# A change to a kernel

A Trainium2 kernel in raw Bass. Each change is traced through the code before it is run; then its result is given, and at the end why.

## The inputs

The reference program's inputs, by name, type and shape:

~~~text
x: float32 [8, 256, 256]
cond_2048: float32 [8, 512]
mask_BxSx1_fk1: float32 [8, 256, 1]
L0_cond_ln_g: float32 [256]
L0_cond_ln_b: float32 [256]
L0_cond_ada_w: float32 [768, 512]
L0_cond_ada_b: float32 [768]
L0_cond_in_proj_w: float32 [1024, 256]
L0_cond_conv_w: float32 [512, 4]
L0_cond_conv_b: float32 [512]
L0_cond_x_proj_w: float32 [96, 512]
L0_cond_dt_proj_w: float32 [512, 64]
L0_cond_dt_proj_b: float32 [512]
L0_cond_A_log: float32 [512, 16]
L0_cond_D_param: float32 [512]
L0_cond_out_proj_w: float32 [256, 512]
L1_cond_ln_w: float32 [256]
L1_cond_ln_b: float32 [256]
L1_cond_Wq: float32 [256, 256]
L1_cond_bq: float32 [256]
L1_cond_Wk: float32 [256, 256]
L1_cond_bk: float32 [256]
L1_cond_Wv: float32 [256, 256]
L1_cond_bv: float32 [256]
L1_cond_W_emb: float32 [512, 512]
L1_cond_b_emb: float32 [512]
L1_cond_ln2_w: float32 [256]
L1_cond_ln2_b: float32 [256]
L1_cond_W_out: float32 [256, 256]
L1_cond_b_out: float32 [256]
~~~

## The kernel

This version passes the check below. Parts that the changes do not touch are left out, as marked.

~~~python
from contextlib import ExitStack
import concourse.bass as bass
from concourse import mybir
F32 = mybir.dt.float32
BF16 = mybir.dt.bfloat16
ALU = mybir.AluOpType
ACT = mybir.ActivationFunctionType
AX = mybir.AxisListType
P = 128
NB, T, D, DI, N = 8, 256, 256, 512, 16
RANK, TAPS, HEADS = 64, 4, 8
DH = D // HEADS
KC = 512 // P
KD = D // P
DC = DI // P
TC = T // P
NQ = 4
UPC = N // NQ
U = DC * UPC
PAD = TAPS - 1
# ... lines 21 to 35 stand in the diff
    _at += _n
NPAR = _at
FIRST, LAST = -24, NB * U + 27
# ... lines 39 to 50 stand in the diff
        def sb(name, shape):
            return ctx.enter_context(nc.sbuf_tensor(name, shape, F32))
        def sbb(name, shape):
            return ctx.enter_context(nc.sbuf_tensor(name, shape, BF16))
        def ps(name, shape):
            return ctx.enter_context(nc.psum_tensor(name, shape, F32))
        def sem(name):
            return ctx.enter_context(nc.semaphore(name))
        par = sb("par", [P, NPAR])
        ident = sb("ident", [P, P])
        blockmask = sb("blockmask", [P, P])
        cT = sb("cT", [P, KC, NB])
        win = sb("win", [P, KD, 2 * DI])
        wxp = sb("wxp", [P, DC, RANK + 2 * N])
        wdt = sb("wdt", [ONES_ROW + 1, DI])
        wo = sb("wo", [P, DC, D])
        wqkvo = sb("wqkvo", [P, 4, KD, D])
        diagW = sb("diagW", [P, DC * TAPS, P])
# ... lines 69 to 76 stand in the diff
        m1s, m1b = sb("m1s", [P, KD, NB]), sb("m1b", [P, KD, NB])
        Aneg = sb("Aneg", [P, DC * N])
        mhalf = sb("mhalf", [P, TC])
        xg = sb("xg", [P, XBUF, TC, D])
        st0, mv0 = sb("st0", [P, TC, 6]), sb("mv0", [P, TC, 2])
        ve0, rs0, nb0 = sb("ve0", [P, TC]), sb("rs0", [P, TC]), sb("nb0", [P, TC])
# ... lines 83 to 97 stand in the diff
        x1 = sb("x1", [P, 2, TC, D])
        st1, mv1 = sb("st1", [P, TC, 6]), sb("mv1", [P, TC, 2])
# ... lines 100 to 106 stand in the diff
        vm = sb("vm", [P, TC, D])
        qT, kT = xT, xh
        att = sb("att", [P, KD, P])
# ... lines 110 to 125 stand in the diff
        s_ld_emb = sem("ld_emb")
        s_ld_win2 = sem("ld_win2")
# ... lines 128 to 134 stand in the diff
        s_sc_ready = sem("sc_ready")
# ... lines 136 to 139 left out
        s_emb_mm = sem("emb_mm")
        s_emb_ready = sem("emb_ready")
        s_m0_ready = sem("m0_ready")
        s_gate8_ready = sem("gate8_ready")
        s_gate_stored = sem("gate_stored")
# ... lines 145 to 155 left out
        s_zraw_ready = sem("zraw_ready")
        s_conv_mm = sem("conv_mm")
        s_uraw_ready = sem("uraw_ready")
        s_u_ready = sem("u_ready")
        s_z_ready = sem("z_ready")
# ... lines 161 to 167 stand in the diff
        s_vexp_ready = sem("vexp_ready")
        s_vln_ready = sem("vln_ready")
        s_dt_sum = sem("dt_sum")
        s_dtu_ready = sem("dtu_ready")
        s_dt_ready = sem("dt_ready")
        s_dtuT_mm = sem("dtuT_mm")
# ... lines 174 to 184 stand in the diff
        s_x1_ready = sem("x1_ready")
# ... lines 186 to 196 left out
        s_qe_ready = sem("qe_ready")
# ... lines 198 to 204 stand in the diff
        s_qT_ready = sem("qT_ready")
# ... lines 206 to 210 left out
        s_att_ready = sem("att_ready")
        s_y_mm = sem("y_mm")
        s_yq_ready = sem("yq_ready")
# ... lines 214 to 219 left out
        s_o_mm = sem("o_mm")
# ... lines 221 to 226 stand in the diff
            s, e = COLS[name]
            return par[:, s + lo:(e if hi is None else s + hi)]
        def xz_bank(b, h):
# ... lines 230 to 235 stand in the diff
        @block.sync
        def _(sp):
            def load_x(b):
                if b >= XBUF:
# ... lines 240 to 257 stand in the diff
                    sp.wait_ge(s_gated, b - 1)
                sp.dma_start(gate[:, b % 2, :], gate_dram[b].unsqueeze(0).to_broadcast([P, D])).then_inc(
                    gate_loaded[b % 2], 16)
            def store(b):
                sp.wait_ge(s_fin_ready, b + 1)
# ... lines 263 to 265 left out
            sp.dma_start(cT[:, :, :], a["cT"].rearrange("(k p) b -> p k b", p=P)).then_inc(s_ld_par, 16)
            sp.dma_start(par[:, :], a["par"]).then_inc(s_ld_par, 16)
            load_x(0)
            load_seg(adaT[:, :, 0], a["ada_wT"], 0, D, s_ld_ada)
            load_seg(adaT[:, :, 1], a["ada_wT"], D, D, s_ld_ada)
# ... lines 271 to 277 stand in the diff
            sp.dma_start(wxp[:, :, :], a["xp_wT"].rearrange("(k p) e -> p k e", p=P)).then_inc(s_ld_w, 16)
# ... lines 279 to 302 stand in the diff
                    load_x(b + 2)
                if b + 1 < NB and b >= 1:
                    load_gate(b + 1)
            sp.wait_ge(s_out_stored, 16 * NB)
        @block.gpsimd
        def _(pool):
# ... lines 309 to 344 left out
            def rstd0(b):
# ... lines 346 to 348 left out
            def softplus_sum(b, h):
                pool.wait_ge(s_vln_ready, 2 * b + h + 1)
                half = slice(2 * h, 2 * h + 2)
# ... lines 352 to 358 stand in the diff
            def softplus_0(b):
# ... lines 360 to 383 stand in the diff
                nc.gpsimd.tensor_tensor(x1[:, b % 2], x1[:, b % 2], xg[:, b % XBUF], ALU.add).then_inc(s_x1_ready, 1)
            def rstd1(b):
# ... lines 386 to 388 left out
            def rstd2(b):
# ... lines 390 to 410 stand in the diff
        @block.scalar
        def _(act):
            def setup():
                act.wait_ge(s_ld_par, 32)
                nc.scalar.activation(cT[:, :, :], cT[:, :, :], ACT.Silu).then_inc(s_sc_ready, 1)
# ... lines 416 to 425 left out
            def modulated(b):
# ... lines 427 to 429 left out
                for k in range(KD):
                    nc.scalar.activation(xnT[:, k, :], PX[:, k, :], ACT.Identity, bias=m0b[:, k, b:b + 1],
                                         scale=m0s[:, k, b:b + 1]).then_inc(s_xn_ready, 1)
            def copy_x(b, h):
                act.wait_ge(s_xz_mm, 4 * b + h + 1)
# ... lines 435 to 469 stand in the diff
                act.wait_ge(s_dt_mm, 2 * b + h + 1)
                if b >= 2:
                    act.wait_ge(s_da_ready, U * (b - 1))
                    act.wait_ge(s_dt_ready, 2 * (b - 1))
                nc.scalar.activation(dt[:, b % 2, half], PX[:, :, :], ACT.Relu).then_inc(s_vpos_ready, 1)
                act.wait_ge(s_conv_mm, 2 * b + 2)
                nc.scalar.activation(vln[:, half], PX[:, :, :], ACT.Abs).then_inc(s_vabs_ready, 1)
                act.wait_ge(s_vabs_ready, 2 * b + h + 1)
                nc.scalar.activation(vln[:, half], vln[:, half], ACT.Exp, scale=-1.0).then_inc(s_vexp_ready, 1)
                act.wait_ge(s_vexp_ready, 2 * b + h + 1)
                nc.scalar.activation(vln[:, half], vln[:, half], ACT.Ln, bias=1.0).then_inc(s_vln_ready, 1)
# ... lines 481 to 487 stand in the diff
                g, dc, q = U * b + i, i // UPC, i % UPC
                if i % (U // 2) == 0:
# ... lines 490 to 502 stand in the diff
                    act.wait_ge(s_yT_mm, b)
                normalize(xh, x1[:, b % 2], rs1, nb1, s_xh_ready)
            def normalize2(b):
# ... lines 506 to 508 left out
            def norm1(b):
# ... lines 510 to 534 left out
            def silu_h(b):
                act.wait_ge(s_yT_mm, b + 1)
                act.wait_ge(s_emb_ready, 1 + 3 * KD)
                for k in range(KD):
                    nc.scalar.activation(xT[:, k, :], PZ[:, k, :], ACT.Silu, bias=m1b[:, k, b:b + 1],
                                         scale=m1s[:, k, b:b + 1]).then_inc(s_hT_ready, 1)
            def copy_x_0(b):
# ... lines 542 to 547 stand in the diff
                copy_u(b, 1)
# ... lines 549 to 564 left out
            for g in range(FIRST, LAST):
                if 0 <= g < NB * U:
                    decays(g // U, g % U)
# ... lines 568 to 575 stand in the diff
                if (g + 9) % U == 0 and 0 <= (g + 9) // U < NB + 3:
                    silus((g + 9) // U)
        @block.vector
        def _(dve):
            V = nc.vector
# ... lines 581 to 586 left out
            def stats0(b):
                dve.wait_ge(x_loaded[b % XBUF], 16 * (b // XBUF + 1))
# ... lines 589 to 591 left out
                stats(b, xg[:, b % XBUF], st0, mv0, s_st0_ready)
# ... lines 593 to 617 stand in the diff
                if b >= 2:
                    dve.wait_ge(s_out_stored, 16 * (b - 1))
                V.tensor_tensor(x1[:, b % 2], PY[:, :, :], gate[:, b % 2, :].unsqueeze(1).to_broadcast([P, TC, D]),
                                ALU.mult).then_inc(s_gated, 1)
            def stats1(b):
# ... lines 623 to 626 left out
            def max_qk(b):
# ... lines 628 to 632 left out
                V.tensor_reduce(kmax[:, :], PZ[:, :, :], AX.X, ALU.max, negate=True).then_inc(s_kmax_ready, 1)
                dve.wait_ge(s_qmax_ready, b + 1)
# ... lines 635 to 658 stand in the diff
                                rq[:, :, :].rearrange("p c h -> p (c h)").unsqueeze(2).to_broadcast(
                                    [P, TC * HEADS, DH]), ALU.mult).then_inc(s_yq_ready, 1)
            def stats2(b):
                dve.wait_ge(s_yq_ready, b + 1)
# ... lines 663 to 673 left out
                V.tensor_tensor(mods[:, 0:2 * KD, :], pm, over_batches(pcol("ada_b")), ALU.add).then_inc(s_mod_ready, 1)
# ... lines 675 to 682 left out
            def setup_rows():
# ... lines 684 to 698 left out
                V.tensor_copy(rows3[low:SPLIT, :], split_f[low:SPLIT]).then_inc(s_rows_ready, 1)
                dve.wait_ge(s_rows_ready, 1)
# ... lines 701 to 707 stand in the diff
                V.tensor_tensor(mods[:, 2 * KD:4 * KD, :], pm, over_batches(pcol("emb_b")),
                                ALU.add).then_inc(s_emb_ready, 1)
# ... lines 710 to 717 left out
            for g in range(FIRST, LAST):
                for dc in range(DC):
                    b = due(g, UPC * dc + UPC + LAG)
                    if b is not None:
# ... lines 722 to 728 stand in the diff
                        step(b)
# ... lines 730 to 738 left out
        def _(pe):
# ... lines 740 to 773 left out
            def in_proj(b, h):
# ... lines 775 to 783 left out
                elif h == 2:
# ... lines 785 to 800 stand in the diff
                elif b >= 1:
                    pe.wait_ge(s_uraw_ready, 2 * b + 1)
# ... lines 803 to 811 stand in the diff
                if b >= 1:
                    pe.wait_ge(s_z_ready, 2 * b + 1)
                if b == 0:
                    pe.wait_ge(s_ld_w, 48)
                for k in range(DC):
# ... lines 817 to 823 stand in the diff
                if h == 0:
                    pe.wait_ge(s_xdbl_ready, b + 1)
                    pe.wait_ge(s_BT_ready, b + 1)
                else:
                    pe.wait_ge(s_vabs_ready, 2 * b + 1)
                for e in range(2):
                    lo = P * (2 * h + e)
                    ins = M(PX[:, e, :], wdt[:, lo:lo + P], xdbl[:, :], start=True, stop=True)
                ins.then_inc(s_dt_mm, 1)
            def transpose_dtu(b, h):
# ... lines 834 to 836 left out
                else:
# ... lines 838 to 886 stand in the diff
                                stop=(k == DC - 1))
                ins.then_inc(s_out_mm, 1)
# ... lines 889 to 918 left out
            def transpose_qk(b):
                pe.wait_ge(s_qe_ready, b + 1)
                pe.wait_ge(s_ke_ready, KD * (b + 1))
                transposes(PZ, qe).then_inc(s_qT_mm, 1)
                pe.wait_ge(s_v_ready, TC * (b + 1))
                transposes(PY, ke).then_inc(s_kT_mm, 1)
# ... lines 925 to 930 stand in the diff
                                start=(c == 0), stop=(c == TC - 1))
                ins.then_inc(s_att_mm, 1)
            def q_times_att(b):
                pe.wait_ge(s_att_ready, KD * (b + 1))
                for c in range(TC):
                    for h in range(KD):
                        ins = M(PY[:, c, P * h:P * h + P], qT[:, h, P * c:P * c + P], att[:, h, :], start=True,
                                stop=True)
                ins.then_inc(s_y_mm, 1)
# ... lines 940 to 962 left out
            def transpose_dtu_0(b):
# ... lines 964 to 980 stand in the diff
                        step(b)
                if g == 0:
                    setup_emb()
def kernel(x, cond_2048, mask_BxSx1_fk1, L0_cond_ln_g, L0_cond_ln_b, L0_cond_ada_w, L0_cond_ada_b, L0_cond_in_proj_w,
# ... lines 985 to 991 left out
    def cols(v):
        v = np.asarray(v)
# ... lines 994 to 1000 stand in the diff
    heads = np.arange(P) // DH
    arrays = {
        "x": x, "cT": np.asarray(cond_2048).T, "par": par, "ident": np.eye(P, dtype=np.float32),
        "blockmask": (heads[:, None] == heads[None, :]).astype(np.float32), "ada_wT": np.asarray(L0_cond_ada_w).T,
# ... lines 1005 to 1011 stand in the diff
    nc = bacc.Bacc("TRN2", target_bir_lowering=False, num_devices=1)
    aps = {k: nc.dram_tensor(f"in_{k}", v.shape, mybir.dt.from_np(v.dtype), kind="ExternalInput").ap()
# ... lines 1014 to 1018 left out
~~~

## The check

Each version is built for the chip and then run in the instruction-level simulator with its race detector on. The run must end, and the outputs must be finite and agree with the reference within bounds. A version can fail by a data race, a semaphore race, a deadlock, NaN or inf, wrong values, a read of memory that it has not written, or a refusal by the build. The simulator fills memory that was never written with NaN and refuses most reads of bytes that still belong to an earlier tile.

## Change 1, to the kernel above

~~~diff
--- before.py
+++ after.py
@@ -21,15 +21,17 @@
 EPS = 1e-5
 BIG = 1e37
 MASKED = 1e6
-XBUF, HBUF, ABUF = 3, 4, 4
-LAG = 3
+XBUF, HBUF, ABUF = 3, 5, 1
+LAG = 2
+PE_QUARTERS = (3,)
+BEHIND = 2
 THIRDS = (0, 64, 96)
 SPLIT = THIRDS[-1] + 1
 ONES_ROW = RANK + 2 * N
 NROWS = 4 * D + NB * T
 COLS = {}
 _at = 0
-for _name, _n in (("A_log", DC * N), ("conv_w", DC * TAPS), ("D_par", DC), ("ln_g", KD),
+for _name, _n in (("A_log", DC * N), ("conv_w", DC * TAPS), ("conv_b", DC), ("D_par", DC), ("ln_g", KD),
                   ("ln_b", KD), ("ada_b", 2 * KD), ("emb_b", 2 * KD), ("ln1_w", KD), ("ln1_b", KD), ("ln2_w", KD),
                   ("ln2_b", KD), ("mask", NB * TC)):
     COLS[_name] = (_at, _at + _n)
@@ -39,12 +41,20 @@
 def due(g, slot):
     b, at = divmod(g - slot, U)
     return b if at == 0 and 0 <= b < NB else None
-def by_dve(g):
-    return g % UPC == UPC - 1
+def by_pe(g):
+    return g % UPC in PE_QUARTERS
+def by_pool(g):
+    return by_pe(g)
+def pe_driven(g):
+    return sum(by_pe(i) for i in range(g))
+def pool_driven(g):
+    return g - pe_driven(g)
+def pe_unit(k):
+    return [g for g in range(NB * U) if by_pe(g)][k]
+def pool_units(g):
+    return sum(by_pool(i) for i in range(g))
 def dve_units(g):
-    return sum(by_dve(i) for i in range(g))
-def pool_units(g):
-    return g - dve_units(g)
+    return g - pool_units(g)
 def build(nc, a, out):
     ctx = ExitStack()
     with ctx:
@@ -69,8 +79,7 @@
         diagD = sb("diagD", [P, DC, P])
         ones3 = sbb("ones3", [SPLIT, T])
         rows3 = sbb("rows3", [SPLIT, NROWS])
-        misc = sb("misc", [ONES_ROW + 1, 2 * D])
-        gb8, gate8 = misc[0:NB, 0:D], misc[0:NB, D:2 * D]
+        gb8, gate8 = sb("gb8", [NB, D]), sb("gate8", [NB, D])
         gate = sb("gate", [P, 2, D])
         mods = sb("mods", [P, 4 * KD, NB])
         m0s, m0b = sb("m0s", [P, KD, NB]), sb("m0b", [P, KD, NB])
@@ -83,15 +92,16 @@
         xhat = sb("xhat", [P, TC, D])
         xnT = xhat
         u = sb("u", [P, 2, DC, T])
-        zs = sb("zs", [P, 2, DC, T])
+        zs = sb("zs", [P, 2, TC, DI])
         xdbl = sb("xdbl", [ONES_ROW + 1, T])
-        BT = sb("BT", [P, 2, TC, N])
+        BT = sb("BT", [P, 2, TC, NQ])
         conv = sb("conv", [P, DC, PAD + T])
         vln = conv[:, :, PAD:]
-        dt = sb("dt", [P, 2, DC, T])
+        dt, dtu = sb("dt", [P, 2, DC, T]), sb("dtu", [P, 2, DC, T])
         dtuT = sb("dtuT", [P, 2, TC, DI])
-        diagB = sb("diagB", [P, 2, TC, N, P])
-        CR = sb("CR", [P, 2, N, T])
+        diagB = sb("diagB", [P, 2, TC, NQ, P])
+        Br = sb("Br", [P, 2, N - NQ * len(PE_QUARTERS), T])
+        Cr = sb("Cr", [P, 2, N, T])
         da = sb("da", [P, ABUF, NQ, T])
         hs = sb("hs", [P, HBUF, NQ, T])
         yg = sb("yg", [P, DC, T])
@@ -100,7 +110,7 @@
         ve1, rs1, nb1 = sb("ve1", [P, TC]), sb("rs1", [P, TC]), sb("nb1", [P, TC])
         xh = sb("xh", [P, TC, D])
         xT = sb("xT", [P, KD, T])
-        qmax, qsum, rq = sb("qmax", [P, TC, HEADS]), sb("qsum", [P, TC, HEADS]), sb("rq", [P, TC, HEADS])
+        qmax, rq = sb("qmax", [P, TC, HEADS]), sb("rq", [P, TC, HEADS])
         qe = sb("qe", [P, TC, D])
         kmax, ksum, rk = sb("kmax", [P, KD]), sb("ksum", [P, KD]), sb("rk", [P, KD])
         ke = sb("ke", [P, KD, T])
@@ -110,16 +120,16 @@
         yq = qe
         st2, mv2 = sb("st2", [P, TC, 6]), sb("mv2", [P, TC, 2])
         ve2, rs2, nb2 = sb("ve2", [P, TC]), sb("rs2", [P, TC]), sb("nb2", [P, TC])
-        c_dram = nc.dram_tensor("c_rows", (2, N, T), F32, kind="Internal").ap()
+        bc_dram = nc.dram_tensor("bc_rows", (2, 2 * N, T), F32, kind="Internal").ap()
         gate_dram = nc.dram_tensor("gate_rows", (NB, D), F32, kind="Internal").ap()
         ring = ps("ring", [P, 2, NQ, T])
-        YT = ps("YT", [P, 2, T])
+        YT = ps("YT", [P, TC, P])
         PX = ps("PX", [P, 2, T])
         PY = ps("PY", [P, 2, T])
         PZ = ps("PZ", [P, 2, T])
         split_f = hs[0:SPLIT, 0:3].rearrange("p s n t -> p (s n t)")
-        adaT = CR[:, 1, 0:3 * KC, :].rearrange("p (k s) e -> p k s e", k=KC)
-        embT = diagB[:, 1].rearrange("p c n e -> p (c n e)")[:, 0:2 * KC * D].rearrange("p (k s e) -> p k s e", k=KC, s=2)
+        adaT = Cr[:, 1, 0:3 * KC, :].rearrange("p (k s) e -> p k s e", k=KC)
+        embT = Br[:, 1, 0:2 * KC, :].rearrange("p (k s) e -> p k s e", k=KC)
         s_ld_par = sem("ld_par")
         s_ld_ident = sem("ld_ident")
         s_ld_ada = sem("ld_ada")
@@ -128,7 +138,6 @@
         s_ld_win = sem("ld_win")
         s_ld_small = sem("ld_small")
         s_ld_w = sem("ld_w")
-        s_ld_convb = sem("ld_convb")
         s_ld_post = sem("ld_post")
         s_pool_const = sem("pool_const")
         s_diags = sem("diags")
@@ -161,7 +170,7 @@
         s_xp_mm = sem("xp_mm")
         s_xdbl_ready = sem("xdbl_ready")
         s_BT_ready = sem("BT_ready")
-        s_c_stored = sem("c_stored")
+        s_bc_stored = sem("bc_stored")
         s_dt_mm = sem("dt_mm")
         s_vpos_ready = sem("vpos_ready")
         s_vabs_ready = sem("vabs_ready")
@@ -174,11 +183,14 @@
         s_dtuT_ready = sem("dtuT_ready")
         s_diagB_ready = sem("diagB_ready")
         s_dbu_mm = sem("dbu_mm")
+        s_dbu_pool = sem("dbu_pool")
         s_da_ready = sem("da_ready")
         s_scan_done = sem("scan_done")
         s_hc_dve = sem("hc_dve")
         s_hc_pool = sem("hc_pool")
         s_y_acc = sem("y_acc")
+        s_ygT_ready = sem("ygT_ready")
+        s_yg_mm = sem("yg_mm")
         s_yg_ready = sem("yg_ready")
         s_out_mm = sem("out_mm")
         s_gated = sem("gated")
@@ -198,7 +210,7 @@
         s_kmax_ready = sem("kmax_ready")
         s_ke_ready = sem("ke_ready")
         s_v_ready = sem("v_ready")
-        s_qrec_step = sem("qrec_step")
+        s_qrec_ready = sem("qrec_ready")
         s_krec_ready = sem("krec_ready")
         s_qT_mm = sem("qT_mm")
         s_kT_mm = sem("kT_mm")
@@ -221,6 +233,7 @@
         s_fin_ready = sem("fin_ready")
         x_loaded = [sem(f"x_loaded{i}") for i in range(XBUF)]
         gate_loaded = [sem(f"gate_loaded{i}") for i in range(2)]
+        b_loaded = [[sem(f"b_loaded{i}_{q}") for q in range(UPC - len(PE_QUARTERS))] for i in range(2)]
         c_loaded = [[sem(f"c_loaded{i}_{q}") for q in range(UPC)] for i in range(2)]
         s_out_stored = sem("out_stored")
         def pcol(name, lo=0, hi=None):
@@ -230,6 +243,8 @@
             return (PX, PY, PZ, ring[:, 1, 0:2, :])[h] if b == 0 else PX
         def conv_bank(b, h):
             return (PX, PY)[h] if b == 0 else PX
+        def flat(bank):
+            return bank.rearrange("p e t -> p (e t)")
         def over_batches(col):
             return col.unsqueeze(2).to_broadcast([P, col.shape[1], NB])
         block = ctx.enter_context(nc.Block())
@@ -240,18 +255,24 @@
                     sp.wait_ge(s_x1_ready, b - XBUF + 1)
                 sp.dma_start(xg[:, b % XBUF], a["x"][b].rearrange("(c p) d -> p c d", p=P)).then_inc(
                     x_loaded[b % XBUF], 16)
-            def broadcast_c(b):
+            def broadcast_bc(b):
                 if b >= 2:
+                    sp.wait_ge(s_dbu_pool, pool_driven(U * (b - 1)))
                     sp.wait_ge(s_hc_dve, dve_units(U * (b - 1)))
                     sp.wait_ge(s_hc_pool, pool_units(U * (b - 1)))
                 if b == 1:
                     sp.wait_ge(s_emb_mm, 2)
                 sp.wait_ge(s_xdbl_ready, b + 1)
-                sp.dma_start(c_dram[b % 2], xdbl[RANK + N:RANK + 2 * N, :]).then_inc(s_c_stored, 16)
-                sp.wait_ge(s_c_stored, 16 * (b + 1))
+                sp.dma_start(bc_dram[b % 2], xdbl[RANK:RANK + 2 * N, :]).then_inc(s_bc_stored, 16)
+                sp.wait_ge(s_bc_stored, 16 * (b + 1))
                 for q in range(UPC):
-                    sp.dma_start(CR[:, b % 2, NQ * q:NQ * q + NQ],
-                                 c_dram[b % 2, NQ * q:NQ * q + NQ].unsqueeze(0).to_broadcast([P, NQ, T])).then_inc(
+                    states = slice(NQ * q, NQ * q + NQ)
+                    if q not in PE_QUARTERS:
+                        sp.dma_start(Br[:, b % 2, states],
+                                     bc_dram[b % 2, states].unsqueeze(0).to_broadcast([P, NQ, T])).then_inc(
+                                         b_loaded[b % 2][q], 16)
+                    sp.dma_start(Cr[:, b % 2, states],
+                                 bc_dram[b % 2, N + NQ * q:N + NQ * q + NQ].unsqueeze(0).to_broadcast([P, NQ, T])).then_inc(
                                      c_loaded[b % 2][q], 16)
             def load_gate(b):
                 if b >= 2:
@@ -271,7 +292,6 @@
             sp.dma_start(ident[:, :], a["ident"]).then_inc(s_ld_ident, 16)
             load_seg(win[:, :, 0:DI], a["in_wT"], 0, DI, s_ld_win)
             load_seg(win[:, :, DI:2 * DI], a["in_wT"], DI, DI, s_ld_win2)
-            sp.dma_start(misc[ONES_ROW:ONES_ROW + 1, :], a["conv_b"].unsqueeze(0)).then_inc(s_ld_convb, 16)
             sp.wait_ge(s_pool_const, 3)
             for p in THIRDS:
                 sp.dma_start(split_f[p:p + 1, :], a["rows"]).then_inc(s_ld_small, 16)
@@ -279,24 +299,24 @@
             sp.dma_start(wdt[0:RANK, :], a["dt_wT"]).then_inc(s_ld_w, 16)
             sp.dma_start(wdt[ONES_ROW:ONES_ROW + 1, :], a["dt_b"].unsqueeze(0)).then_inc(s_ld_w, 16)
             load_x(1)
-            sp.dma_start(gb8, a["ada_b"][2 * D:3 * D].unsqueeze(0).to_broadcast([NB, D])).then_inc(s_ld_emb, 16)
+            sp.dma_start(gb8[:, :], a["ada_b"][2 * D:3 * D].unsqueeze(0).to_broadcast([NB, D])).then_inc(s_ld_emb, 16)
             load_seg(adaT[:, :, 2], a["ada_wT"], 2 * D, D, s_ld_emb)
             load_seg(embT[:, :, 0], a["W_emb"], 0, D, s_ld_emb)
             load_seg(embT[:, :, 1], a["W_emb"], D, D, s_ld_emb)
-            broadcast_c(0)
+            broadcast_bc(0)
             sp.dma_start(wo[:, :, :], a["out_wT"].rearrange("(k p) e -> p k e", p=P)).then_inc(s_ld_post, 16)
             for i, w in enumerate(("Wq", "Wk", "Wv", "W_out")):
                 sp.dma_start(wqkvo[:, i], a[w].rearrange("(k p) e -> p k e", p=P)).then_inc(s_ld_post, 16)
             sp.dma_start(blockmask[:, :], a["blockmask"]).then_inc(s_ld_post, 16)
             load_x(2)
             sp.wait_ge(s_gate8_ready, 1)
-            sp.dma_start(gate_dram, gate8).then_inc(s_gate_stored, 16)
+            sp.dma_start(gate_dram, gate8[:, :]).then_inc(s_gate_stored, 16)
             sp.wait_ge(s_gate_stored, 16)
             load_gate(0)
             load_gate(1)
             for b in range(1, NB + 3):
                 if b < NB:
-                    broadcast_c(b)
+                    broadcast_bc(b)
                 if b >= 3:
                     store(b - 3)
                 if b + 2 < NB:
@@ -352,7 +372,10 @@
                 nc.gpsimd.tensor_tensor(dt[:, b % 2, half], dt[:, b % 2, half], vln[:, half], ALU.add).then_inc(
                     s_dt_sum, 1)
                 pool.wait_ge(s_dt_sum, 2 * b + h + 1)
-                nc.gpsimd.tensor_tensor(vln[:, half], dt[:, b % 2, half], u[:, b % 2, half],
+                if b >= 2:
+                    pool.wait_ge(s_dbu_pool, pool_driven(U * (b - 1)))
+                    pool.wait_ge(s_dtuT_mm, 2 * (b - 1))
+                nc.gpsimd.tensor_tensor(dtu[:, b % 2, half], dt[:, b % 2, half], u[:, b % 2, half],
                                         ALU.mult).then_inc(s_dtu_ready, 1)
                 pool.wait_ge(s_dtu_ready, 2 * b + h + 1)
                 nc.gpsimd.memset(dt[:, b % 2, half, 0:1], BIG).then_inc(s_dt_ready, 1)
@@ -360,24 +383,28 @@
                 softplus_sum(b, 0)
             def softplus_1(b):
                 softplus_sum(b, 1)
-            def diagonals(b, q):
-                if q == 0:
-                    pool.wait_ge(s_BT_ready, b + 1)
-                    if b == 1:
-                        pool.wait_ge(s_emb_mm, 2)
-                    if b >= 2:
-                        pool.wait_ge(s_dbu_mm, U * (b - 1))
+            def diagonals(b):
+                pool.wait_ge(s_BT_ready, b + 1)
+                if b >= 2:
+                    pool.wait_ge(s_dbu_mm, pe_driven(U * (b - 1)))
                 nc.gpsimd.tensor_tensor(
-                    diagB[:, b % 2, :, NQ * q:NQ * q + NQ, :],
-                    ident[:, :].unsqueeze(1).unsqueeze(1).to_broadcast([P, TC, NQ, P]),
-                    BT[:, b % 2, :, NQ * q:NQ * q + NQ].unsqueeze(3).to_broadcast([P, TC, NQ, P]),
-                    ALU.mult).then_inc(s_diagB_ready, 1)
+                    diagB[:, b % 2], ident[:, :].unsqueeze(1).unsqueeze(1).to_broadcast([P, TC, NQ, P]),
+                    BT[:, b % 2].unsqueeze(3).to_broadcast([P, TC, NQ, P]), ALU.mult).then_inc(s_diagB_ready, 1)
+            def inputs_of(b, i):
+                g, dc, q = U * b + i, i // UPC, i % UPC
+                if dc == 0:
+                    pool.wait_ge(b_loaded[b % 2][q], 16 * (b // 2 + 1))
+                if g >= HBUF:
+                    pool.wait_ge(s_y_acc, g - HBUF + 1)
+                nc.gpsimd.tensor_tensor(
+                    hs[:, g % HBUF], dtu[:, b % 2, dc, :].unsqueeze(1).to_broadcast([P, NQ, T]),
+                    Br[:, b % 2, NQ * q:NQ * q + NQ, :], ALU.mult).then_inc(s_dbu_pool, 1)
             def states_times_c(b, i):
                 g, q = U * b + i, i % UPC
                 pool.wait_ge(s_scan_done, g + 1)
                 if i < UPC:
                     pool.wait_ge(c_loaded[b % 2][q], 16 * (b // 2 + 1))
-                nc.gpsimd.tensor_tensor(hs[:, g % HBUF], hs[:, g % HBUF], CR[:, b % 2, NQ * q:NQ * q + NQ, :],
+                nc.gpsimd.tensor_tensor(hs[:, g % HBUF], hs[:, g % HBUF], Cr[:, b % 2, NQ * q:NQ * q + NQ, :],
                                         ALU.mult).then_inc(s_hc_pool, 1)
             def residual(b):
                 pool.wait_ge(s_gated, b + 1)
@@ -390,21 +417,15 @@
                 if b >= 1:
                     pool.wait_ge(s_yh_ready, TC * b)
                 rstd(s_st2_ready, b, mv2, ve2, rs2, nb2, s_ve2_ready, s_rs2_ready, s_nbp2)
-            def diagonals_0(b):
-                diagonals(b, 0)
-            def diagonals_1(b):
-                diagonals(b, 1)
-            def diagonals_2(b):
-                diagonals(b, 2)
-            def diagonals_3(b):
-                diagonals(b, 3)
             for g in range(FIRST, LAST):
-                if 0 <= g < NB * U and not by_dve(g):
-                    states_times_c(g // U, g % U)
+                if 0 <= g < NB * U and not by_pe(g):
+                    inputs_of(g // U, g % U)
+                if 0 <= g - BEHIND < NB * U and by_pool(g - BEHIND):
+                    states_times_c((g - BEHIND) // U, (g - BEHIND) % U)
                 if g == -20:
                     setup_diags()
-                for slot, step in ((-21, rstd0), (-7, softplus_0), (-6, diagonals_0), (-5, softplus_1), (-4, diagonals_1),
-                                   (-3, diagonals_2), (-2, diagonals_3), (21, residual), (22, rstd1), (33, rstd2)):
+                for slot, step in ((-21, rstd0), (-7, softplus_0), (-5, softplus_1), (-4, diagonals),
+                                   (21, residual), (23, rstd1), (33, rstd2)):
                     b = due(g, slot)
                     if b is not None:
                         step(b)
@@ -435,35 +456,38 @@
                 if b == 0:
                     act.wait_ge(s_pool_const, 9)
                 else:
-                    act.wait_ge(s_dtuT_mm, 2 * b)
+                    act.wait_ge(s_dt_sum, 2 * b)
                 nc.scalar.activation(vln[:, 2 * h:2 * h + 2, :], xz_bank(b, h)[:, :, :], ACT.Copy).then_inc(s_xin_ready, 1)
             def copy_u(b, h):
                 act.wait_ge(s_conv_mm, 2 * b + h + 1)
                 if b >= 2:
                     act.wait_ge(s_y_acc, U * (b - 2) + U - UPC + 1)
-                nc.scalar.activation(u[:, b % 2, 2 * h:2 * h + 2, :], conv_bank(b, h)[:, :, :], ACT.Copy).then_inc(
-                    s_uraw_ready, 1)
+                for e in range(2):
+                    dc = 2 * h + e
+                    ins = nc.scalar.activation(u[:, b % 2, dc, :], conv_bank(b, h)[:, e, :], ACT.Identity,
+                                               bias=pcol("conv_b", dc, dc + 1))
+                ins.then_inc(s_uraw_ready, 1)
             def copy_z(b):
                 act.wait_ge(s_xz_mm, 4 * b + 3)
                 if b >= 2:
-                    act.wait_ge(s_yg_ready, DC * (b - 1))
-                nc.scalar.activation(zs[:, b % 2, 0:2, :], xz_bank(b, 2)[:, :, :], ACT.Copy).then_inc(s_zraw_ready, 1)
+                    act.wait_ge(s_yg_mm, 2 * (b - 1))
+                nc.scalar.activation(zs[:, b % 2, 0, :], flat(xz_bank(b, 2)), ACT.Copy).then_inc(s_zraw_ready, 1)
             def silu_z(b):
                 act.wait_ge(s_xz_mm, 4 * b + 4)
-                nc.scalar.activation(zs[:, b % 2, 2:4, :], xz_bank(b, 3)[:, :, :], ACT.Silu).then_inc(s_z_ready, 1)
+                nc.scalar.activation(zs[:, b % 2, 1, :], flat(xz_bank(b, 3)), ACT.Silu).then_inc(s_z_ready, 1)
                 act.wait_ge(s_zraw_ready, b + 1)
-                nc.scalar.activation(zs[:, b % 2, 0:2, :], zs[:, b % 2, 0:2, :], ACT.Silu).then_inc(s_z_ready, 1)
+                nc.scalar.activation(zs[:, b % 2, 0, :], zs[:, b % 2, 0, :], ACT.Silu).then_inc(s_z_ready, 1)
             def silu_u(b):
                 act.wait_ge(s_uraw_ready, 2 * b + 2)
                 nc.scalar.activation(u[:, b % 2], u[:, b % 2], ACT.Silu).then_inc(s_u_ready, 1)
             def copy_xdbl(b):
                 act.wait_ge(s_xp_mm, b + 1)
                 if b >= 1:
-                    act.wait_ge(s_c_stored, 16 * b)
+                    act.wait_ge(s_bc_stored, 16 * b)
                 nc.scalar.activation(xdbl[0:ONES_ROW, :], PX[0:ONES_ROW, 0, :], ACT.Copy).then_inc(s_xdbl_ready, 1)
                 if b >= 2:
-                    act.wait_ge(s_diagB_ready, UPC * (b - 1))
-                nc.scalar.activation(BT[:, b % 2].rearrange("p c n -> p (c n)"), PX[:, 1, 0:TC * N],
+                    act.wait_ge(s_diagB_ready, b - 1)
+                nc.scalar.activation(BT[:, b % 2].rearrange("p c n -> p (c n)"), PX[:, 1, 0:TC * NQ],
                                      ACT.Copy).then_inc(s_BT_ready, 1)
             def softplus_parts(b, h):
                 half = slice(2 * h, 2 * h + 2)
@@ -481,7 +505,7 @@
             def copy_dtuT(b, h):
                 act.wait_ge(s_dtuT_mm, 2 * b + h + 1)
                 if b >= 2:
-                    act.wait_ge(s_dbu_mm, U * (b - 1))
+                    act.wait_ge(s_dbu_mm, pe_driven(U * (b - 1)))
                 nc.scalar.activation(dtuT[:, b % 2, :, 2 * P * h:2 * P * h + 2 * P], PX[:, :, :],
                                      ACT.Copy).then_inc(s_dtuT_ready, 1)
             def decays(b, i):
@@ -490,13 +514,28 @@
                     act.wait_ge(s_dt_ready, 2 * b + i // (U // 2) + 1)
                 if g == 0:
                     act.wait_ge(s_aneg_ready, 1)
-                if g >= ABUF:
-                    act.wait_ge(s_scan_done, g - ABUF + 1)
+                if by_pe(g):
+                    k = pe_driven(g)
+                    dst = da[:, k % ABUF]
+                    if k >= ABUF:
+                        act.wait_ge(s_scan_done, pe_unit(k - ABUF) + 1)
+                else:
+                    dst = ring[:, g % 2]
+                    if g >= 2 and by_pool(g - 2):
+                        act.wait_ge(s_scan_done, g - 1)
+                    elif g >= 2:
+                        act.wait_ge(s_hc_dve, dve_units(g - 1))
+                    else:
+                        act.wait_ge(s_z_ready, 2)
                 for j in range(NQ):
                     c = N * dc + NQ * q + j
-                    ins = nc.scalar.activation(da[:, g % ABUF, j, :], dt[:, b % 2, dc, :], ACT.Exp,
-                                               scale=Aneg[:, c:c + 1])
+                    ins = nc.scalar.activation(dst[:, j, :], dt[:, b % 2, dc, :], ACT.Exp, scale=Aneg[:, c:c + 1])
                 ins.then_inc(s_da_ready, 1)
+            def copy_yg(b, h):
+                act.wait_ge(s_yg_mm, 2 * b + h + 1)
+                if b >= 1:
+                    act.wait_ge(s_out_mm, b)
+                nc.scalar.activation(yg[:, 2 * h:2 * h + 2, :], PY[:, :, :], ACT.Copy).then_inc(s_yg_ready, 1)
             def normalize1(b):
                 act.wait_ge(s_rs1_ready, 2 * b + 2)
                 if b >= 1:
@@ -542,6 +581,10 @@
                 copy_x(b, 0)
             def copy_x_1(b):
                 copy_x(b, 1)
+            def copy_yg_0(b):
+                copy_yg(b, 0)
+            def copy_yg_1(b):
+                copy_yg(b, 1)
             def copy_u_0(b):
                 copy_u(b, 0)
             def copy_u_1(b):
@@ -568,8 +611,8 @@
                 for slot, step in ((-18, normalize0), (-17, modulated), (-16, copy_x_0), (-15, copy_x_1),
                                    (-14, copy_u_0), (-13, copy_u_1), (-11, copy_z), (-7, copy_xdbl),
                                    (-6, softplus_parts_0), (-5, softplus_parts_1), (-3, copy_dtuT_0), (-2, copy_dtuT_1),
-                                   (25, normalize1), (26, norm1), (29, exp_qk), (30, mask_v), (31, copy_qT),
-                                   (32, copy_kT), (36, normalize2)):
+                                   (18, copy_yg_0), (19, copy_yg_1), (25, normalize1), (26, norm1), (29, exp_qk),
+                                   (30, mask_v), (31, copy_qT), (32, copy_kT), (36, normalize2)):
                     b = due(g, slot)
                     if b is not None:
                         step(b)
@@ -593,25 +636,28 @@
             def scan_unit(b, i):
                 g, q = U * b + i, i % UPC
                 dve.wait_ge(s_da_ready, g + 1)
-                dve.wait_ge(s_dbu_mm, g + 1)
-                if g >= HBUF:
-                    dve.wait_ge(s_y_acc, g - HBUF + 1)
-                driven = ring[:, g % 2].rearrange("p n t -> p (n t)")
-                states = driven if by_dve(g) else hs[:, g % HBUF].rearrange("p n t -> p (n t)")
-                V.tensor_tensor_scan(states, da[:, g % ABUF].rearrange("p n t -> p (n t)"), driven, 0.0, ALU.mult,
-                                     ALU.add).then_inc(s_scan_done, 1)
-                if by_dve(g):
+                if by_pe(g):
+                    k = pe_driven(g)
+                    dve.wait_ge(s_dbu_mm, k + 1)
+                    if g >= HBUF:
+                        dve.wait_ge(s_y_acc, g - HBUF + 1)
+                    decays, driven = flat(da[:, k % ABUF]), flat(ring[:, g % 2])
+                else:
+                    dve.wait_ge(s_dbu_pool, pool_driven(g + 1))
+                    decays, driven = flat(ring[:, g % 2]), flat(hs[:, g % HBUF])
+                states = flat(hs[:, g % HBUF]) if by_pool(g) else flat(ring[:, g % 2])
+                V.tensor_tensor_scan(states, decays, driven, 0.0, ALU.mult, ALU.add).then_inc(s_scan_done, 1)
+                if not by_pool(g):
                     dve.wait_ge(s_scan_done, g + 1)
                     if i < UPC:
                         dve.wait_ge(c_loaded[b % 2][q], 16 * (b // 2 + 1))
-                    V.tensor_tensor(hs[:, g % HBUF], ring[:, g % 2], CR[:, b % 2, NQ * q:NQ * q + NQ, :],
+                    V.tensor_tensor(hs[:, g % HBUF], ring[:, g % 2], Cr[:, b % 2, NQ * q:NQ * q + NQ, :],
                                     ALU.mult).then_inc(s_hc_dve, 1)
             def gate_y(b, dc):
                 dve.wait_ge(s_y_acc, U * b + UPC * (dc + 1))
                 dve.wait_ge(s_z_ready, 2 * b + 2)
-                if b >= 1:
-                    dve.wait_ge(s_out_mm, b)
-                V.tensor_tensor(yg[:, dc, :], YT[:, 0, :], zs[:, b % 2, dc, :], ALU.mult).then_inc(s_yg_ready, 1)
+                z = zs[:, b % 2, :, P * dc:P * dc + P]
+                V.tensor_tensor(z, YT[:, :, :], z, ALU.mult).then_inc(s_ygT_ready, 1)
             def gate_x(b):
                 dve.wait_ge(s_out_mm, b + 1)
                 dve.wait_ge(gate_loaded[b % 2], 16 * (b // 2 + 1))
@@ -635,24 +681,19 @@
                 V.tensor_tensor(qe[:, :, :].rearrange("p c (h e) -> p (c h) e", h=HEADS), heads,
                                 qmax[:, :, :].rearrange("p c h -> p (c h)").unsqueeze(2).to_broadcast(
                                     [P, TC * HEADS, DH]), ALU.subtract).then_inc(s_qsub_ready, 1)
-            def sums_qk(b):
-                dve.wait_ge(s_qe_ready, b + 1)
-                V.tensor_reduce(qsum[:, :, :].rearrange("p c h -> p (c h)"),
-                                qe[:, :, :].rearrange("p c (h e) -> p (c h) e", h=HEADS), AX.X,
-                                ALU.add).then_inc(s_qrec_step, 1)
+            def sum_k(b):
                 dve.wait_ge(s_ke_ready, KD * (b + 1))
                 V.reciprocal(rk[:, :], ksum[:, :]).then_inc(s_krec_ready, 1)
-                dve.wait_ge(s_qrec_step, 2 * b + 1)
-                V.reciprocal(rq[:, :, :], qsum[:, :, :]).then_inc(s_qrec_step, 1)
             def head_blocks(b):
                 dve.wait_ge(s_att_mm, b + 1)
                 dve.wait_ge(s_krec_ready, b + 1)
                 for k in range(KD):
                     V.scalar_tensor_tensor(att[:, k, :], PZ[:, 0, P * k:P * k + P], rk[:, k:k + 1], blockmask[:, :],
                                            ALU.mult, ALU.mult).then_inc(s_att_ready, 1)
+                V.reciprocal(rq[:, :, :].rearrange("p c h -> p (c h)"), PZ[:, 1, 0:TC * HEADS]).then_inc(s_qrec_ready, 1)
             def normalize_q(b):
                 dve.wait_ge(s_y_mm, b + 1)
-                dve.wait_ge(s_qrec_step, 2 * b + 2)
+                dve.wait_ge(s_qrec_ready, b + 1)
                 dve.wait_ge(s_qT_mm, b + 1)
                 V.tensor_tensor(yq[:, :, :].rearrange("p c (h e) -> p (c h) e", h=HEADS),
                                 PY[:, :, :].rearrange("p c (h e) -> p (c h) e", h=HEADS),
@@ -701,7 +742,7 @@
             def setup_gate8():
                 dve.wait_ge(s_emb_mm, 1)
                 dve.wait_ge(s_ld_emb, 64)
-                V.tensor_tensor(gate8, PY[0:NB, 0, :], gb8, ALU.add).then_inc(s_gate8_ready, 1)
+                V.tensor_tensor(gate8[:, :], PY[0:NB, 0, :], gb8[:, :], ALU.add).then_inc(s_gate8_ready, 1)
             def add_emb_bias():
                 dve.wait_ge(s_emb_mm, 2)
                 pm = PZ[:, 0, 0:2 * KD * NB].rearrange("p (j b) -> p j b", b=NB)
@@ -722,7 +763,7 @@
                         gate_y(b, dc)
                 if 0 <= g < NB * U:
                     scan_unit(g // U, g % U)
-                for slot, step in ((-22, stats0), (20, gate_x), (22, stats1), (26, max_qk), (28, sums_qk),
+                for slot, step in ((-22, stats0), (21, gate_x), (22, stats1), (27, max_qk), (29, sum_k),
                                    (31, head_blocks), (32, normalize_q), (33, stats2), (40, finish)):
                     b = due(g, slot)
                     if b is not None:
@@ -785,16 +826,22 @@
                     pe.wait_ge(s_uraw_ready, 2 * b + 2)
                 elif h == 3:
                     pe.wait_ge(s_zraw_ready, b + 1)
-                for e in range(2):
-                    lo = P * (2 * h + e)
+                if h < 2:
+                    for e in range(2):
+                        lo = P * (2 * h + e)
+                        for k in range(KD):
+                            ins = M(xz_bank(b, h)[:, e, :], win[:, k, lo:lo + P], xnT[:, k, :], start=(k == 0),
+                                    stop=(k == KD - 1))
+                else:
+                    c = h - 2
                     for k in range(KD):
-                        ins = M(xz_bank(b, h)[:, e, :], win[:, k, lo:lo + P], xnT[:, k, :], start=(k == 0), stop=(k == KD - 1))
+                        ins = M(flat(xz_bank(b, h)), xnT[:, k, P * c:P * c + P], win[:, k, DI:2 * DI], start=(k == 0),
+                                stop=(k == KD - 1))
                 ins.then_inc(s_xz_mm, 1)
             def convolve(b, h):
                 pe.wait_ge(s_xin_ready, 2 * b + h + 1)
                 if b == 0 and h == 0:
                     pe.wait_ge(s_diags, 3)
-                    pe.wait_ge(s_ld_convb, 16)
                     pe.wait_ge(s_pool_const, 9)
                 elif b >= 1 and h == 0:
                     pe.wait_ge(s_xin_ready, 2 * b + 2)
@@ -803,9 +850,8 @@
                 for e in range(2):
                     dc = 2 * h + e
                     dst = conv_bank(b, h)[:, e, :]
-                    M(dst, misc[ONES_ROW:ONES_ROW + 1, P * dc:P * dc + P], xdbl[ONES_ROW:ONES_ROW + 1, :], start=True, stop=False)
                     for s in range(TAPS):
-                        ins = M(dst, diagW[:, TAPS * dc + s, :], conv[:, dc, s:s + T], start=False, stop=(s == TAPS - 1))
+                        ins = M(dst, diagW[:, TAPS * dc + s, :], conv[:, dc, s:s + T], start=(s == 0), stop=(s == TAPS - 1))
                 ins.then_inc(s_conv_mm, 1)
             def x_proj(b):
                 pe.wait_ge(s_u_ready, b + 1)
@@ -817,7 +863,8 @@
                     M(PX[0:RANK + 2 * N, 0, :], wxp[:, k, :], u[:, b % 2, k, :], start=(k == 0), stop=(k == DC - 1))
                 for c in range(TC):
                     for k in range(DC):
-                        ins = M(PX[:, 1, N * c:N * c + N], u[:, b % 2, k, P * c:P * c + P], wxp[:, k, RANK:RANK + N],
+                        ins = M(PX[:, 1, NQ * c:NQ * c + NQ], u[:, b % 2, k, P * c:P * c + P],
+                                wxp[:, k, RANK + NQ * PE_QUARTERS[0]:RANK + NQ * PE_QUARTERS[0] + NQ],
                                 start=(k == 0), stop=(k == DC - 1))
                 ins.then_inc(s_xp_mm, 1)
             def dt_proj(b, h):
@@ -838,49 +885,59 @@
                     pe.wait_ge(s_dtuT_ready, 2 * b + 1)
                 for c in range(TC):
                     for e in range(2):
-                        ins = nc.tensor.transpose(PX[:, c, P * e:P * e + P], vln[:, 2 * h + e, P * c:P * c + P], ident[:, :])
+                        ins = nc.tensor.transpose(PX[:, c, P * e:P * e + P], dtu[:, b % 2, 2 * h + e, P * c:P * c + P],
+                                                  ident[:, :])
                 ins.then_inc(s_dtuT_mm, 1)
             def drive(b, i):
-                g, dc, q = U * b + i, i // UPC, i % UPC
-                if i % (U // 2) == 0:
+                g, dc = U * b + i, i // UPC
+                if i % (U // 2) == UPC - 1:
                     pe.wait_ge(s_dtuT_ready, 2 * b + i // (U // 2) + 1)
                 if dc == 0:
-                    pe.wait_ge(s_diagB_ready, UPC * b + q + 1)
-                if g == 1:
-                    pe.wait_ge(s_z_ready, 1)
-                if g >= 2:
-                    if by_dve(g - 2):
-                        pe.wait_ge(s_hc_dve, dve_units(g - 1))
-                    else:
-                        pe.wait_ge(s_scan_done, g - 1)
+                    pe.wait_ge(s_diagB_ready, b + 1)
+                if by_pool(g - 2):
+                    pe.wait_ge(s_scan_done, g - 1)
+                else:
+                    pe.wait_ge(s_hc_dve, dve_units(g - 1))
                 for c in range(TC):
                     for j in range(0, NQ, 2):
                         ins = M(ring[:, g % 2, j:j + 2, P * c:P * c + P], dtuT[:, b % 2, c, P * dc:P * dc + P],
-                                diagB[:, b % 2, c, NQ * q + j:NQ * q + j + 2, :], start=True, stop=True,
-                                skip_group_check=True)
+                                diagB[:, b % 2, c, j:j + 2, :], start=True, stop=True, skip_group_check=True)
                 ins.then_inc(s_dbu_mm, 1)
             def sum_states(b, i):
                 g, dc, q = U * b + i, i // UPC, i % UPC
                 if q == 0:
                     if DC * b + dc >= 1:
-                        pe.wait_ge(s_yg_ready, DC * b + dc)
-                    M(YT[:, 0, :], diagD[:, dc, :], u[:, b % 2, dc, :], start=True, stop=False)
-                if by_dve(g):
+                        pe.wait_ge(s_ygT_ready, DC * b + dc)
+                    for c in range(TC):
+                        M(YT[:, c, :], u[:, b % 2, dc, P * c:P * c + P], diagD[:, dc, :], start=(c == 0), stop=False,
+                          skip_group_check=True)
+                if by_pool(g):
+                    pe.wait_ge(s_hc_pool, pool_units(g + 1))
+                else:
                     pe.wait_ge(s_hc_dve, dve_units(g + 1))
+                for j in range(NQ):
+                    for c in range(TC):
+                        ins = M(YT[:, c, :], hs[:, g % HBUF, j, P * c:P * c + P], ident[:, :], is_transpose=True,
+                                start=False, stop=(q == UPC - 1 and j == NQ - 1 and c == TC - 1), skip_group_check=True)
+                ins.then_inc(s_y_acc, 1)
+            def transpose_yg(b, h):
+                pe.wait_ge(s_ygT_ready, DC * b + 2 * h + 2)
+                if b == 0 and h == 0:
+                    pe.wait_ge(s_gate8_ready, 1)
+                elif h == 0:
+                    pe.wait_ge(s_yq_ready, b)
                 else:
-                    pe.wait_ge(s_hc_pool, pool_units(g + 1))
-                for j in range(NQ):
-                    ins = M(YT[:, 0, :], ident[:, :], hs[:, g % HBUF, j, :], start=False,
-                            stop=(q == UPC - 1 and j == NQ - 1))
-                ins.then_inc(s_y_acc, 1)
+                    pe.wait_ge(s_yg_ready, 2 * b + 1)
+                for e in range(2):
+                    for c in range(TC):
+                        lo = P * (2 * h + e)
+                        ins = nc.tensor.transpose(PY[:, e, P * c:P * c + P], zs[:, b % 2, c, lo:lo + P], ident[:, :])
+                ins.then_inc(s_yg_mm, 1)
             def out_proj(b):
                 if b == 0:
                     pe.wait_ge(s_ld_post, 16 * 6)
                     pe.wait_ge(s_rows_ready, 1)
-                    pe.wait_ge(s_gate8_ready, 1)
-                else:
-                    pe.wait_ge(s_yq_ready, b)
-                pe.wait_ge(s_yg_ready, DC * (b + 1))
+                pe.wait_ge(s_yg_ready, 2 * (b + 1))
                 for c in range(TC):
                     for k in range(DC):
                         ins = M(PY[:, c, :], yg[:, k, P * c:P * c + P], wo[:, k, :], start=(k == 0),
@@ -925,6 +982,11 @@
             def k_times_v(b):
                 pe.wait_ge(s_kT_ready, b + 1)
                 pe.wait_ge(s_qT_ready, b + 1)
+                for c in range(TC):
+                    for h in range(KD):
+                        lo = HEADS * c + HEADS // KD * h
+                        M(PZ[:, 1, lo:lo + HEADS // KD], qT[:, h, P * c:P * c + P], blockmask[:, 0::DH], start=True,
+                          stop=True)
                 for h in range(KD):
                     for c in range(TC):
                         ins = M(PZ[:, 0, P * h:P * h + P], kT[:, c, P * h:P * h + P], vm[:, c, P * h:P * h + P],
@@ -964,17 +1026,21 @@
                 transpose_dtu(b, 0)
             def transpose_dtu_1(b):
                 transpose_dtu(b, 1)
+            def transpose_yg_0(b):
+                transpose_yg(b, 0)
+            def transpose_yg_1(b):
+                transpose_yg(b, 1)
             setup_ada()
             for g in range(FIRST, LAST):
-                if 0 <= g + 1 < NB * U:
+                if 0 <= g + 1 < NB * U and by_pe(g + 1):
                     drive((g + 1) // U, (g + 1) % U)
                 if 0 <= g - LAG < NB * U:
                     sum_states((g - LAG) // U, (g - LAG) % U)
                 for slot, step in ((-19, transpose_x), (-18, in_proj_0), (-17, in_proj_1), (-16, convolve_0),
                                    (-15, convolve_1), (-13, in_proj_2), (-12, in_proj_3), (-10, x_proj), (-9, dt_proj_0),
                                    (-8, dt_proj_1), (-6, transpose_dtu_0), (-4, transpose_dtu_1),
-                                   (19, out_proj), (24, transpose_x1), (25, q_and_k),
-                                   (27, v_rows), (29, transpose_qk), (30, k_times_v), (31, q_times_att),
+                                   (17, transpose_yg_0), (18, transpose_yg_1), (20, out_proj), (25, transpose_x1),
+                                   (26, q_and_k), (27, v_rows), (29, transpose_qk), (30, k_times_v), (31, q_times_att),
                                    (35, transpose_y), (38, output)):
                     b = due(g, slot)
                     if b is not None:
@@ -994,7 +1060,7 @@
         v = v.reshape(v.shape[0] // P, P, -1)
         return v.transpose(1, 0, 2).reshape(P, -1)
     par = np.concatenate([
-        cols(L0_cond_A_log), cols(L0_cond_conv_w), cols(L0_cond_D_param),
+        cols(L0_cond_A_log), cols(L0_cond_conv_w), cols(L0_cond_conv_b), cols(L0_cond_D_param),
         cols(L0_cond_ln_g), cols(L0_cond_ln_b), cols(np.asarray(L0_cond_ada_b)[:2 * D]), cols(L1_cond_b_emb),
         cols(L1_cond_ln_w), cols(L1_cond_ln_b), cols(L1_cond_ln2_w), cols(L1_cond_ln2_b),
         cols(np.asarray(mask_BxSx1_fk1).reshape(-1))], axis=1)
@@ -1005,7 +1071,7 @@
         "ada_b": L0_cond_ada_b, "in_wT": np.asarray(L0_cond_in_proj_w).T, "xp_wT": np.asarray(L0_cond_x_proj_w).T,
         "dt_wT": np.asarray(L0_cond_dt_proj_w).T, "dt_b": L0_cond_dt_proj_b, "out_wT": np.asarray(L0_cond_out_proj_w).T, "Wq": L1_cond_Wq,
         "Wk": L1_cond_Wk, "Wv": L1_cond_Wv, "W_out": L1_cond_W_out, "W_emb": L1_cond_W_emb,
-        "conv_b": L0_cond_conv_b, "rows": np.concatenate([np.asarray(v).reshape(1, -1) for v in (
+        "rows": np.concatenate([np.asarray(v).reshape(1, -1) for v in (
             L1_cond_bq, L1_cond_bk, L1_cond_bv, L1_cond_b_out, mask_BxSx1_fk1)], axis=1),
     }
     arrays = {k: np.ascontiguousarray(v) for k, v in arrays.items()}
~~~

### Trace

1. Hunks in order.
- Constants: HBUF 4→5, ABUF 4→1, LAG 3→2, `PE_QUARTERS = (3,)`, `BEHIND = 2`; conv_b joins `par`.
- Unit helpers: quarter 3 is PE-driven and Pool-multiplied. Quarters 0 to 2 are Pool-driven and DVE-multiplied.
- Buffers: misc is split, zs is time-major, BT and diagB are smaller, and dtu and Br are new. YT becomes [P, TC, P]; embT moves onto Br[:, 1].
- Semaphores: s_dbu_pool, s_ygT_ready, s_yg_mm, s_qrec_ready, b_loaded.
- SP: `broadcast_bc` stores 32 rows and broadcasts B and C.
- Pool: dtu, one `diagonals`, `inputs_of` writing hs, and delayed `states_times_c`.
- ACT: biased copy_u, flat z copies, decays into ring or da, copy_yg.
- DVE: scan operands vary, gate_y works in place on zs, and the q sum is replaced by a reciprocal from PZ[:, 1].
- PE: z projection, transposing sum_states, transpose_yg, and per-head q sums.

2. Space, bytes per partition. dtu +8192, Br +24576, diagB 32768→8192, da 16384→4096, hs +4096, BT -192, qsum -64, par +16. Gb8 and gate8 together match misc at 2048. The net is slightly negative, so SBUF does not grow.

3. PSUM size. ring takes 8 KiB, YT now 1 KiB, and PX, PY, PZ 2 KiB each. Would PX straddle a bank? That depends on whether the raw allocator aligns to banks, which the printed lines do not show. It remains a small build risk, since `flat(xz_bank(b, h))` is a 512-column output.

4. Br indices. q = 0, 1, 2 gives states 0:4, 4:8, 8:12 of 12, which is in bounds. embT uses Br[:, 1, 0:8]. Batch 1's broadcast is preceded by `sp.wait_ge(s_emb_mm, 2)`, so it lands after the embedding matmuls.

5. Ring. Units 0 and 1 are written by ACT after `act.wait_ge(s_z_ready, 2)`, which frees ring[:, 1, 0:2] from silu_z(0). Unit 2 waits hc_dve >= dve_units(1) = 1. Unit 3 is driven by PE: g-2 = 1 is a DVE unit, so it waits dve_units(2) = 2. Unit 5 decays: g-2 = 3 is by_pool, so it waits scan_done >= 4. Each wait covers the last reader of that half.

6. da with one slot. k = 1 is unit 7, and `pe_unit(0) + 1` = 4, so scan 3 is complete. The boundary column uses BIG in dt, and dtu is computed before that memset by the s_dtu_ready wait.

7. hs reuse. `inputs_of` for g = 5 waits y_acc >= 1. PE sums unit 0 at slot 2, after the DVE product at slot 0, so there is no cycle. Unit 7's scan waits y_acc >= 3; PE sums unit 2 at slot 4. Pool multiplies unit 3 at slot 5, which PE sums in slot 5. Unit 8 at Pool slot 8 needs y_acc 4. No deadlock appears.

8. The first writers of hs. Formerly, in the pipeline, Pool only multiplied hs after a scan, and the first compute write of hs there was the DVE scan. Now `nc.gpsimd.tensor_tensor(hs[:, g % HBUF], dtu..., Br...)` writes slot 0 at g = 0, slot 1 at g = 1 and slot 2 at g = 2. But `split_f = hs[0:SPLIT, 0:3]` still aliases exactly those slots (3 × 1024 = 3072 = NROWS floats). SP loads them with `sp.dma_start(split_f[p:p + 1, :], a["rows"])`, and DVE's setup_rows reads them, ending with `V.tensor_copy(rows3[low:SPLIT, :], split_f[low:SPLIT])` incrementing s_rows_ready, then `dve.wait_ge(s_rows_ready, 1)`.
That last wait protected hs for DVE's own later scan. What protects it from Pool?

9. Pool's waits before unit 0: `b_loaded[0][0] >= 16`, no y_acc wait since g < HBUF, and the dtu chain. b_loaded comes from SP after s_xdbl_ready (ACT), after s_xp_mm (PE), after s_u_ready (ACT). The dtu chain comes through s_vln_ready from ACT and s_dt_mm from PE. SP issued the rows DMA earlier on its queue, but per the Trainium skill's DMA page, issue order is not completion, and nothing on this chain waits s_ld_small. The only DVE work visibly upstream is stats0(0) and the m0 scales for modulated(0). In the printed slot list DVE has nothing between -22 and 20 besides setup. The printed uses of s_rows_ready are DVE's own and `pe.wait_ge(s_rows_ready, 1)` in out_proj(0) at slot 20, too late.

10. Could setup_rows precede the m0 increment on DVE? Its call site is left out. The rows are loaded after both win halves while ada_wT is first in the SP queue, and setup_rows is defined after the modulation helpers, which suggests it runs after them. The old code required only that it precede scan 0. Pool's printed waits contain no such edge, so its write of partitions 0:97 of hs slots 0 to 2 is unordered with the DVE reads of split_f.

11. sum_states. c = 0 has start=True and clears YT's bits; c = 1 without start then overwrites fresh columns. The fp32 transposes follow with start=False. The Trainium skill's PSUM page says only 1- and 2-byte transposes never accumulate; for fp32 adding it does not speak directly. Shapes: u slice [dim, time] against diagD gives [time, dim], matching zs. sum(q = 0) of the next dc waits s_ygT_ready, which closes YT.

12. Gating. transpose_yg_0 at 17 needs ygT_ready 4b+2, and transpose_yg_1 at 18 needs 4b+4, met by gate_y at slot 18 after the sum at slot 17. PY is freed by gate8_ready or yq_ready. The second half waits yg_ready 2b+1, and copy_yg waits out_mm >= b. copy_z waits `s_yg_mm, 2 * (b - 1)`, the last reader of that zs half.

13. vln and u. copy_x waits `s_dt_sum, 2 * b`, Pool's last read of vln, since dtu left that buffer. copy_u's y_acc target 16(b-2)+13 covers the diagD read of dc = 3. Both close.

14. q sums. `blockmask[:, 0::DH]` has 4 columns; outputs at 0, 4, 8, 12 of PZ[:, 1] fill TC*HEADS = 16. Their groups end before PZ[:, 0]'s start, which clears bits and keeps data. head_blocks waits s_att_mm, so the reciprocal reads complete sums.

15. Weighing. The strongest finding is the moved first write: Pool fills hs slots 0 to 2 while split_f's reader on DVE has no printed edge to Pool. It is met around unit 0, ahead of any numeric comparison. YT's alignment and fp32 transpose accumulation are lesser doubts. The forecast is a data race on hs between Pool's inputs_of and setup_rows, with the reservation that setup_rows' call site is unseen.

Verdict before the run: it fails with a data race (chance of passing: 40 in 100).

### Result

The version passed the check. It also gave the right result on a Trainium2 chip.

## Why change 1 passed

A near version failed with a data race:

~~~text
PsumBankConflict: PSUM bank conflict (core 0): DVE READ(PZ) and the earlier PE WRITE(PZ) both use PSUM bank 7, partitions 0-31, and nothing orders them: the earlier instruction is PE instruction #546 and engine DVE is only synchronized with PE instructions through #542.
Prior Instruction I-4150 :  PE Matmult out=[dt.float32@PZ_set+268:[[512, 128], [1, 4]]] in=[dt.float32@blockmask_set:[[128, 128], [32, 4]], dt.float32@xT_set+384:[[512, 128], [1, 128]]] start_tensor_calc=True stop_tensor_calc=True tile_size=(128, 128) tile_position=(0, 0)  update:S[qsum_mm]++1
[cut]
~~~

From that version to this one:

~~~diff
--- before.py
+++ after.py
@@ -211,5 +211,4 @@
         s_ke_ready = sem("ke_ready")
         s_v_ready = sem("v_ready")
-        s_qsum_mm = sem("qsum_mm")
         s_qrec_ready = sem("qrec_ready")
         s_krec_ready = sem("krec_ready")
@@ -692,5 +691,4 @@
                     V.scalar_tensor_tensor(att[:, k, :], PZ[:, 0, P * k:P * k + P], rk[:, k:k + 1], blockmask[:, :],
                                            ALU.mult, ALU.mult).then_inc(s_att_ready, 1)
-                dve.wait_ge(s_qsum_mm, b + 1)
                 V.reciprocal(rq[:, :, :].rearrange("p c h -> p (c h)"), PZ[:, 1, 0:TC * HEADS]).then_inc(s_qrec_ready, 1)
             def normalize_q(b):
@@ -985,4 +983,9 @@
                 pe.wait_ge(s_kT_ready, b + 1)
                 pe.wait_ge(s_qT_ready, b + 1)
+                for c in range(TC):
+                    for h in range(KD):
+                        lo = HEADS * c + HEADS // KD * h
+                        M(PZ[:, 1, lo:lo + HEADS // KD], qT[:, h, P * c:P * c + P], blockmask[:, 0::DH], start=True,
+                          stop=True)
                 for h in range(KD):
                     for c in range(TC):
@@ -990,10 +993,4 @@
                                 start=(c == 0), stop=(c == TC - 1))
                 ins.then_inc(s_att_mm, 1)
-                for c in range(TC):
-                    for h in range(KD):
-                        lo = HEADS * c + HEADS // KD * h
-                        ins = M(PZ[:, 1, lo:lo + HEADS // KD], qT[:, h, P * c:P * c + P], blockmask[:, 0::DH], start=True,
-                                stop=True)
-                ins.then_inc(s_qsum_mm, 1)
             def q_times_att(b):
                 pe.wait_ge(s_att_ready, KD * (b + 1))
~~~

`PZ` is [P, 2, T] in fp32, 2 KiB per partition: one PSUM bank, number 7 in the message. The per-head sums go to `PZ[:, 1, ...]` and the attention blocks to `PZ[:, 0, ...]`. DVE's `head_blocks` reads `PZ[:, 0, ...]` once its waits on `s_att_mm` and `s_krec_ready` pass; of these only the first covers PE's writes to `PZ`.

In the near version the four sum matmuls followed `ins.then_inc(s_att_mm, 1)`, and only the reciprocal waited for `s_qsum_mm`. The message names PE instruction #546, at `PZ_set+268`: 256 + 12, the last of the four. DVE was ordered only through #542, so the increment on `s_att_mm` was likely there. The DVE reader is cut off; it is likely the first `scalar_tensor_tensor`. The bytes are disjoint, but the Trainium skill's page on PSUM says any two engines in one bank and quadrant collide.

Here the sums are issued first and the last attention matmul alone increments `s_att_mm`. The skill's TensorE page says matmuls complete in program order, so that one wait covers both sets of matmuls before any of the three DVE reads in `head_blocks`. The later `start=True` in the same bank clears bits, not the finished sums. The version also gave the right result on a chip.

The trace in hindsight. The forecast was wrong. Steps 8 to 10 took Pool's first write of `hs` to be unordered with DVE's reads of `split_f`. Step 9 assumed that DVE has nothing between slots -22 and 20. That list is per batch: with U = 16, `stats0` of batch 1 falls at g = -6, and `rstd0` of batch 1 runs on Pool at g = -5, before `inputs_of` at g = 0. `rstd0`'s body is left out, but the printed call in `rstd2` passes `s_st2_ready` to `rstd`, so a wait on `s_st0_ready` is likely. If `setup_rows` is called before g = -6, which its unseen call site decides, that orders its reads before Pool's write. Step 10 also calls `ada_wT` first in the SP queue, but the printed loads of `cT`, `par` and x of batch 0 come before it.

Step 14 described the right lines, yet checked only accumulation bits and complete sums. It never asked whether DVE's reads of `PZ[:, 0, ...]` could meet PE's writes to `PZ[:, 1, ...]` in the same bank. Step 3's alignment doubt is settled by the message: `PZ` in bank 7 fits ring in 0 to 3 and a full bank each for `YT`, `PX`, `PY` and `PZ`.

To carry over. When a result is added to a PSUM bank that another engine already reads, check that the semaphore wait before that engine's first read of the bank covers every matmul writing any part of it in the same quadrants, except those that themselves wait for that read. Before claiming that two engines share no edge, expand per-slot schedules over the next batch too.
